# A change to a kernel

A Trainium2 kernel in raw Bass. Each change is traced through the code before it is run; then its result is given, and at the end why.

## The inputs

The reference program's inputs, by name, type and shape:

~~~text
L0_attn_x: float32 [2, 1024, 128]
L0_attn_q_w: float32 [128, 128]
L0_attn_q_b: float32 [128]
L0_attn_k_w: float32 [128, 128]
L0_attn_k_b: float32 [128]
L0_attn_v_w: float32 [128, 128]
L0_attn_v_b: float32 [128]
L0_attn_out_w: float32 [128, 128]
L0_attn_out_b: float32 [128]
L0_attn_proj: float32 [32, 8]
L0_attn_gamma: float32 [128]
L0_attn_beta: float32 [128]
L0_ffn_norm_w: float32 [128]
L0_ffn_wq: float32 [128, 2048]
L0_ffn_keys: float32 [8, 32, 2, 128]
L0_ffn_expert_down: float32 [1024, 128]
L0_ffn_expert_up: float32 [1024, 128]
L1_attn_Wq: float32 [128, 128]
L1_attn_Wk: float32 [128, 128]
L1_attn_Wv: float32 [128, 128]
L1_attn_Wo: float32 [128, 128]
L1_ffn_gate_w: float32 [15, 128]
L1_ffn_fc1_w: float32 [15, 256, 128]
L1_ffn_fc1_b: float32 [15, 256]
L1_ffn_geglu_mult: float32 [15, 128]
L1_ffn_fc2_w: float32 [15, 128, 128]
L1_ffn_fc2_b: float32 [15, 128]
L1_ffn_s_fc1_w: float32 [512, 128]
L1_ffn_s_fc1_b: float32 [512]
L1_ffn_s_geglu_mult: float32 [256]
L1_ffn_s_fc2_w: float32 [128, 256]
L1_ffn_s_fc2_b: float32 [128]
L2_attn_Wq: float32 [2, 128, 128]
L2_attn_Wk: float32 [128, 128]
L2_attn_Wv: float32 [128, 128]
L2_attn_Wo: float32 [128, 256]
L2_ffn_router_weight: float32 [32, 128]
L2_ffn_e_score_bias: float32 [32]
L2_ffn_gate_up_proj: float32 [32, 128, 128]
L2_ffn_down_proj: float32 [32, 128, 64]
L2_ffn_shared_gate_w: float32 [128, 128]
L2_ffn_shared_up_w: float32 [128, 128]
L2_ffn_shared_down_w: float32 [128, 128]
L3_attn_Wq: float32 [128, 1024]
L3_attn_Wk: float32 [128, 1024]
L3_attn_Wv: float32 [128, 1024]
L3_attn_Wg: float32 [128, 1024]
L3_attn_Wa: float32 [128, 16]
L3_attn_ba: float32 [16]
L3_attn_Wo: float32 [1024, 128]
L3_attn_gn_w: float32 [1024]
L3_attn_gn_b: float32 [1024]
L3_ffn_w_gate: float32 [352, 128]
L3_ffn_w_up: float32 [352, 128]
L3_ffn_w_down: float32 [128, 352]
~~~

## The kernel

This version passes the check below. Parts that the changes do not touch are left out, as marked.

~~~python
from contextlib import ExitStack
from itertools import zip_longest
import numpy as np
import concourse.bass as bass
from concourse import mybir
FP32 = mybir.dt.float32
FP32R = mybir.dt.float32r
BF16 = mybir.dt.bfloat16
I32 = mybir.dt.int32
ALU = mybir.AluOpType
ACT = mybir.ActivationFunctionType
AX = mybir.AxisListType
P = 128
B = 2
T = 1024
NT = B * T // P
CT = T // P
GT = 4
NG = NT // GT
LN_EPS = 1e-5
BIG = 1e30
STAGE_COUNTERS = ("""
    pk_tile_in pk_sim pk_sim_out pk_sim_t pk_sim_t_out pk_sim_high pk_sim_low pk_best pk_second pk_cand
    pk_sums pk_sums_out pk_masked pk_paired pk_combined pk_added_out pk_hidden pk_gelu pk_weighted
    pk_product pk_product_out pk_folded pk_scaled pk_rest pk_least pk_added pk_below pk_last_paired pk_last_added
# ... lines 26 to 32 stand in the diff
    fv_k_tok_out fv_state fv_state_new fv_sums_tok fv_attn fv_attn_t fv_attn_t_out fv_out fv_res fv_val fv_var
    fv_std fv_rstd fv_final fv_biased
""", """
# ... lines 36 to 61 left out
        self.sem = sem
        self.base = 1
    def at(self, n):
        return self.base + n
    def passed(self, n):
        self.base += n
class Core:
# ... lines 69 to 80 left out
        self.xnT = self.keep("x_norm_t", [P, NT * P])
# ... lines 82 to 86 left out
        self.ones = self.keep("ones", [P, P])
        self.ones_row = self.ones[0:1, :]
        self.comb_dram = nc.dram_tensor("comb_dram", (PART, B * T), FP32, kind="Internal").ap()
        self.banks = ctx.enter_context(nc.psum_tensor("bank", [P, 8, 512], FP32))
        self.bank = [self.banks[:, i, :] for i in range(8)]
    def keep(self, name, shape, dt=FP32):
        return self.ctx.enter_context(self.nc.sbuf_tensor(name, shape, dt))
# ... lines 94 to 136 left out
class Norm:
    ACT_TILE = GT - 1
# ... lines 139 to 145 left out
        self.xn_ready_act, self.xn_ready = k.counter("xn_ready_act"), k.counter("xn_ready")
        self.transposed, self.copied = k.counter("xn_transposed"), k.counter("xnT_copied")
# ... lines 148 to 169 left out
    def vector(self, dve):
        k, nc, mv, rstd = self.k, self.k.nc, self.k.mv, self.rstd
        self.moments(dve)
        for t in range(NT):
            if t % GT == self.ACT_TILE:
                continue
            nc.vector.tensor_scalar(k.xn[:, t, :], k.x[:, t, :], mv[:, t, 0:1], rstd[:, t:t + 1],
                                    ALU.subtract, ALU.mult).then_inc(self.xn_ready.sem, 1)
    def tensor(self, pe, groups=range(NG)):
        k, nc = self.k, self.k.nc
        for g in groups:
            for j in range(GT):
                t = g * GT + j
                if j == self.ACT_TILE:
                    pe.wait_ge(self.xn_ready_act.sem, self.xn_ready_act.at(g + 1))
# ... lines 185 to 194 left out
    def scales(self, act):
        k, nc = self.k, self.k.nc
        self.roots_of(act)
        for t in range(self.ACT_TILE, NT, GT):
            nc.scalar.activation(k.xn[:, t, :], k.x[:, t, :], ACT.Identity, bias=self.shift[:, t:t + 1],
                                 scale=self.rstd[:, t:t + 1]).then_inc(self.xn_ready_act.sem, 1)
# ... lines 201 to 204 left out
    def passed(self, turn=True, act=NG, dve=NT - NG):
        self.var_ready.passed(self.roots)
        self.std_ready.passed(self.roots)
        self.affine.passed(1)
        self.xn_ready.passed(dve)
        self.xn_ready_act.passed(act)
        self.transposed.passed(NG * turn)
        self.copied.passed(NG * turn)
# ... lines 213 to 246 left out
PK_PAIRS = PK_H // 2
# ... lines 248 to 296 left out
def product_key_ffn(k, pk, load=None):
# ... lines 298 to 309 left out
    with ExitStack() as ctx:
# ... lines 311 to 404 left out
        def _(pe):
# ... lines 406 to 415 left out
            def turn(i, e):
                to = (low_ps, high_ps)[e]
# ... lines 418 to 430 left out
            def hide(i, e):
                if e == 1:
                    pe.wait_ge(gelu.sem, gelu.at(2 * i + 1))
                elif i < NT - 1:
                    pe.wait_ge(sim_t_out.sem, sim_t_out.at(2 * i + 4))
                else:
                    pe.wait_ge(gelu.sem, gelu.at(2 * i))
                for c in range(NCH // 2):
                    at = e * HALF + c * P
                    ins = nc.tensor.matmul(high_ps[:, c * P:(c + 1) * P], pk.down[:, at:at + P],
                                           k.xnT[:, i * P:(i + 1) * P], start=True, stop=True)
                ins.then_inc(hidden.sem, 1)
# ... lines 443 to 454 left out
            def combine_pair(i, c):
# ... lines 456 to 461 left out
                first, last = c == 0, c == PK_PAIRS - 1
# ... lines 463 to 611 left out
        def _(dve):
# ... lines 613 to 644 left out
            def weigh(i, half):
                if half != 1:
                    dve.wait_ge(added_out.sem, added_out.at(i + 1))
                    dve.wait_ge(gelu.sem, gelu.at(2 * i + 2))
                    dve.wait_ge(product.sem, product.at(i))
                else:
                    dve.wait_ge(last_added.sem, last_added.at(1))
                of = slice(0, PK_E) if half is None else half_of(half)
                signal = last_weighted if half == 1 else weighted
                nc.vector.tensor_tensor(weights[:, of], added_sb[:, of], gelus[:, i % 2, of], ALU.mult).then_inc(signal.sem, 1)
            def measure_added(tiles):
                dve.wait_ge(added.sem, added.at(tiles[-1] + 1))
# ... lines 657 to 723 left out
PART = P // 2
# ... lines 725 to 739 left out
class ExpertInputs:
# ... lines 741 to 743 left out
        self.gate = s("gate", [P, m.experts])
# ... lines 745 to 751 left out
    def load(self, sp):
        m = self.m
        units_dram, gate_dram, key_bias_dram, down_bias_dram = self.dram
        sp.dma_start(self.gate[:], gate_dram).then_inc(self.loaded.sem, 16)
# ... lines 756 to 759 left out
        for first, end, part_in in zip([0] + self.ends, self.ends, self.units_in):
            sp.dma_start(self.raw[:, first:end, 0:m.width],
                         units_dram[first:end].rearrange("u p n -> p u n")).then_inc(part_in.sem, 16)
# ... lines 763 to 766 left out
        for sig in self.units_in:
# ... lines 768 to 772 left out
        U = m.units
# ... lines 774 to 777 left out
def experts_ffn(k, ew, load_next=None):
    nc, m, new = k.nc, ew.m, not ew.ready
    ew.ready = True
    inp = ew.inputs
    high, low, small = ew.high, ew.low, ew.small
    raw, gate, key_bias, down_bias = inp.raw, inp.gate, inp.key_bias, inp.down_bias
# ... lines 784 to 794 stand in the diff
    LAG = 4
    HB = LAG + 1
    AHEAD = LAG
    ACT_TILE = GT - 1
# ... lines 799 to 805 stand in the diff
    with ExitStack() as ctx:
        s = lambda name, shape, dt=FP32: k.scratch(ctx, "unit_" + name, shape, dt)
        var, std, rstd, shift = s("var", [P, NT]), s("std", [P, NT]), s("rstd", [P, NT]), s("shift", [P, NT])
        x_high, x_low = s("x_high", [P, NT * P], FP32R), s("x_low", [P, NT * P], FP32R)
        comb_rows, comb = s("comb_rows", [PART, 2, 512]), s("comb", [P, COMB_SLOTS, 512])
        gact, hid = s("gact", [P, 2, 512]), s("hid", [P, HB, 512])
        hid_high, hid_low = s("hid_high", [P, HB, 512], FP32R), s("hid_low", [P, HB, 512], FP32R)
        out_t = s("out_t", [P, 512])
        lg, ex, key = s("logits", [P, NT, E]), s("exp", [P, NT, E]), s("keys", [P, NT, E])
        top = s("top", [P, NT, 8])
        st, r = s("stat", [P, NT]), s("recip", [P, NT])
        tok = s("comb_tok", [P, NT, PART])
# ... lines 818 to 830 stand in the diff
                sp.wait_ge(comb_out.sem, comb_out.at(g + 1))
                sp.dma_start(k.comb_dram[0:C, group_of(g)], comb_rows[0:C, g % 2, :]).then_inc(stored.sem, 16)
            def spread_comb(i):
# ... lines 834 to 836 left out
                if i >= COMB_SLOTS:
                    sp.wait_ge(weighted.sem, weighted.at(i - COMB_SLOTS + 1))
                for h in range(m.halves):
                    rows = slice(h * P // m.halves, (h + 1) * P // m.halves)
                    c = u * m.halves + h
                    sp.dma_start(comb[rows, i % COMB_SLOTS, :], k.comb_dram[c:c + 1, group_of(g)]
                                 .to_broadcast([P // m.halves, 512])).then_inc(comb_in[i % COMB_SLOTS].sem, 16)
            store_comb(0)
            for i in range(ALL):
# ... lines 846 to 851 left out
        def _(pool):
            def leave_low(u):
                pool.wait_ge(w_high.sem, w_high.at(u + 1))
                nc.gpsimd.tensor_tensor(low[:, u, :], raw[:, u, 0:3 * P], high[:, u, :].bitcast(FP32),
                                        ALU.subtract).then_inc(w_low_pool.sem, 1)
            def split_hidden(i):
# ... lines 858 to 865 stand in the diff
            for i in range(ALL):
# ... lines 867 to 875 stand in the diff
                        pe.wait_ge(xn_ready_act.sem, xn_ready_act.at(g + 1))
                    else:
                        pe.wait_ge(xn_ready.sem, xn_ready.at(g * (GT - 1) + j + 1))
                    ins = nc.tensor.transpose(norm_ps[g][:, j * P:(j + 1) * P], k.xn[:, t, :], k.ident[:])
                ins.then_inc(transposed.sem, 1)
            def route(g):
# ... lines 882 to 899 stand in the diff
                    ins = nc.tensor.transpose(comb_t_ps[g][:, j * P:(j + 1) * P], tok[:, g * GT + j, :], k.ident[:])
                ins.then_inc(comb_t.sem, 1)
            def project(to, col, i):
                g, u = divmod(i, U)
                tokens = group_of(g)
                w_hi, w_lo = high[:, u, col:col + P], low[:, u, col:col + P]
                nc.tensor.matmul(to, w_hi, x_high[:, tokens], start=True, stop=False)
                nc.tensor.matmul(to, w_hi, x_low[:, tokens], start=False, stop=False)
# ... lines 908 to 928 stand in the diff
            def project_down(i):
                g, u = divmod(i, U)
# ... lines 931 to 937 stand in the diff
                        nc.tensor.matmul(to, down_bias[0:C, :], comb_rows[0:C, g % 2, :], start=True, stop=False)
                pe.wait_ge(rounded.sem, rounded.at(i + 1))
                w_hi, w_lo = high[:, u, 2 * P:3 * P], low[:, u, 2 * P:3 * P]
                nc.tensor.matmul(to, w_hi, hid_high[:, i % HB, :], start=(u == 0 and not m.biased), stop=False)
                nc.tensor.matmul(to, w_lo, hid_high[:, i % HB, :], start=False, stop=False)
                pe.wait_ge(hidden.sem, hidden.at(i + 1))
                nc.tensor.matmul(to, w_hi, hid_low[:, i % HB, :], start=False, stop=(u == U - 1)).then_inc(down.sem, 1)
            def turn_out(g):
                pe.wait_ge(down_out.sem, down_out.at(g + 1))
                for j in range(GT):
                    ins = nc.tensor.transpose(out_ps[g % 2][:, j * P:(j + 1) * P], out_t[:, j * P:(j + 1) * P], k.ident[:])
                ins.then_inc(turned.sem, 1)
# ... lines 950 to 962 stand in the diff
                if i - 1 in OUT:
                    turn_out(OUT[i - 1])
                if LAG <= i < ALL + LAG:
# ... lines 966 to 971 stand in the diff
                nc.scalar.activation(k.xn[:, t, :], k.x[:, t, :], ACT.Identity, bias=shift[:, t:t + 1],
                                     scale=rstd[:, t:t + 1]).then_inc(xn_ready_act.sem, 1)
            def read_x(g):
                act.wait_ge(transposed.sem, transposed.at(g + 1))
                nc.scalar.copy(k.xnT[:, group_of(g)], norm_ps[g]).then_inc(copied.sem, 1)
                nc.scalar.copy(x_high[:, group_of(g)], norm_ps[g]).then_inc(x_rounded.sem, 1)
            def round_weights(first, end):
# ... lines 979 to 987 stand in the diff
                if g >= 2:
                    act.wait_ge(stored.sem, stored.at(16 * (g - 1)))
                    act.wait_ge(down.sem, down.at(U * (g - 2) + 1))
                nc.scalar.copy(comb_rows[:, g % 2, :], comb_t_ps[g]).then_inc(comb_out.sem, 1)
            def activate(i):
                act.wait_ge(gate_done.sem, gate_done.at(i + 1))
                if i >= 2:
                    act.wait_ge(product.sem, product.at(i - 1))
                b = small[:, i % U, 1:2] if m.biased else 0.0
                nc.scalar.activation(gact[:, i % 2, :], gate_ps[i % 2], m.func, bias=b).then_inc(gated.sem, 1)
            def round_hidden(i):
                act.wait_ge(weighted.sem, weighted.at(i + 1))
                if i >= HB:
                    act.wait_ge(down.sem, down.at(i - HB + 1))
                nc.scalar.copy(hid_high[:, i % HB, :], hid[:, i % HB, :]).then_inc(rounded.sem, 1)
            def read_out(g):
                act.wait_ge(down.sem, down.at(U * (g + 1)))
                if g >= 1:
                    act.wait_ge(turned.sem, turned.at(g))
                nc.scalar.copy(out_t[:], out_ps[g % 2]).then_inc(down_out.sem, 1)
            act.wait_ge(var_ready.sem, var_ready.at(1))
            nc.scalar.activation(std[:], var[:], ACT.Sqrt).then_inc(std_ready.sem, 1)
            round_weights(0, 1)
# ... lines 1011 to 1047 stand in the diff
        def _(dve):
            def normalise(g):
                for t in range(g * GT, g * GT + ACT_TILE):
                    nc.vector.tensor_scalar(k.xn[:, t, :], k.x[:, t, :], k.mv[:, t, 0:1], rstd[:, t:t + 1],
                                            ALU.subtract, ALU.mult).then_inc(xn_ready.sem, 1)
            def leave_x_low(g):
                dve.wait_ge(x_rounded.sem, x_rounded.at(g + 1))
# ... lines 1055 to 1070 stand in the diff
                nc.vector.drain()
# ... lines 1072 to 1078 stand in the diff
                    nc.vector.drain()
            def rank(tiles):
                for t in tiles:
                    nc.vector.max(top[:, t, :], ranked[:, t, :])
                nc.vector.drain()
            def choose(tiles):
                ts, n = slice(tiles[0], tiles[-1] + 1), len(tiles)
                nc.vector.tensor_tensor(key[:, ts, :], ranked[:, ts, :], over(top[:, ts, m.top - 1], n), ALU.is_ge)
                nc.vector.drain()
            def keep(tiles):
                ts = slice(tiles[0], tiles[-1] + 1)
                nc.vector.tensor_tensor(lg[:, ts, :], ex[:, ts, :], key[:, ts, :], ALU.mult)
                nc.vector.drain()
            def total(tiles):
                ts = slice(tiles[0], tiles[-1] + 1)
                nc.vector.tensor_reduce(st[:, ts], lg[:, ts, :], axis=AX.X, op=ALU.add)
                nc.vector.drain()
                if m.biased:
                    nc.vector.tensor_scalar(st[:, ts], st[:, ts], GEGLU_SUM_EPS, 2.0, ALU.add, ALU.mult)
                else:
                    nc.vector.tensor_scalar(st[:, ts], st[:, ts], SWIGLU_SUM_MIN, 2.0, ALU.max, ALU.mult)
                nc.vector.drain()
                nc.vector.reciprocal(r[:, ts], st[:, ts])
                nc.vector.drain()
            def weigh(g):
                ts = slice(g * GT, (g + 1) * GT)
                nc.vector.tensor_tensor(tok[:, ts, 0:E], lg[:, ts, :], over(r[:, ts], GT), ALU.mult).then_inc(comb_ready.sem, 1)
            def leave_low(u):
                dve.wait_ge(w_high.sem, w_high.at(u + 1))
                nc.vector.tensor_tensor(low[:, u, :], raw[:, u, 0:3 * P], high[:, u, :].bitcast(FP32),
                                        ALU.subtract).then_inc(w_low_dve.sem, 1)
            def multiply(i):
                dve.wait_ge(up_done.sem, up_done.at(i + 1))
                dve.wait_ge(gated.sem, gated.at(i + 1))
# ... lines 1113 to 1117 left out
                ins.then_inc(product.sem, 1)
            def hide(i):
# ... lines 1120 to 1122 left out
                if i >= HB:
                    dve.wait_ge(hidden.sem, hidden.at(i - HB + 1))
                if m.biased:
                    ins = nc.vector.scalar_tensor_tensor(hid[:, i % HB, :], product_of(i), small[:, i % U, 2:3],
                                                         comb[:, slot, :], op0=ALU.mult, op1=ALU.mult)
                else:
                    ins = nc.vector.tensor_tensor(hid[:, i % HB, :], product_of(i), comb[:, slot, :], ALU.mult)
                ins.then_inc(weighted.sem, 1)
            def add(g):
                dve.wait_ge(turned.sem, turned.at(g + 1))
                xg = k.x[:, g * GT:(g + 1) * GT, :].rearrange("p t d -> p (t d)")
                nc.vector.tensor_tensor(xg, xg, out_ps[g % 2], ALU.add).then_inc(added.sem, 1)
# ... lines 1135 to 1141 left out
            nc.vector.drain()
            nc.vector.scalar_tensor_tensor(shift[:], k.mv[:, :, 0], -1.0, rstd[:], op0=ALU.mult,
                                           op1=ALU.mult).then_inc(affine.sem, 1)
# ... lines 1145 to 1183 stand in the diff
                    add(OUT[i - 1])
    if new:
# ... lines 1186 to 1194 stand in the diff
    for slot, sig in enumerate(comb_in):
        sig.passed(landed * len(range(slot, ALL, COMB_SLOTS)))
    xn_ready.passed(NT - NG)
    w_high.passed(U * new)
    w_low_pool.passed(POOL_UNITS * new)
    w_low_dve.passed(DVE_UNITS * new)
    for sig in (gate_done, up_done, gated, product, weighted, rounded, hidden, down):
        sig.passed(ALL)
# ... lines 1203 to 1208 left out
def favor_attention(k, a):
# ... lines 1210 to 1217 left out
    H, D, M, G, V, NGR = FV_H, FV_D, FV_M, FV_G, FV_V, FV_GR
    SLOTS = 3
    with ExitStack() as ctx:
# ... lines 1221 to 1240 left out
        bank = k.bank
# ... lines 1242 to 1248 left out
        turned = lambda n: n - n // CT
        ENDS = (4, 8, 12, 14, 16)
        BEGINS = (0,) + ENDS[:-1]
        POOLED = len(ENDS) - 1
        @block.sync
        def _(sp):
            for to, name in loads:
                sp.dma_start(to[:], a[name]).then_inc(loaded.sem, 16)
            for to, name in rows:
                sp.dma_start(to[:], a[name].to_broadcast([P, P])).then_inc(loaded.sem, 16)
        @block.gpsimd
        def _(pool):
# ... lines 1261 to 1266 left out
            def finish(i):
                tiles = slice(BEGINS[i], ENDS[i])
# ... lines 1269 to 1277 left out
                nc.gpsimd.tensor_tensor(k.x[:, tiles, :], k.x[:, tiles, :], xs, ALU.add).then_inc(final.sem, 1)
# ... lines 1279 to 1300 left out
        def _(pe):
            def project(i, g):
                pe.wait_ge(n_.copied.sem, n_.copied.at(max(g, i) + 1))
                if g >= 1:
                    pe.wait_ge(squared.sem, squared.at(2 * g + i - 1))
                nc.tensor.matmul(proj_ps[i][:], qkw[:, i, :], k.xnT[:, group(g)], start=True, stop=True).then_inc(proj.sem, 1)
            def project_values(g):
                pe.wait_ge(n_.copied.sem, n_.copied.at(max(g, 2) + 1))
# ... lines 1309 to 1323 left out
            def turn_keys(n):
                pe.wait_ge(features.sem, features.at(2 * (n // GT) + 2))
                if n >= 1:
                    pe.wait_ge(k_tok_out.sem, k_tok_out.at(turned(n)))
                else:
                    pe.wait_ge(n_.copied.sem, n_.copied.at(NG))
# ... lines 1330 to 1342 left out
            def add_past(n):
                pe.wait_ge(state_new.sem, state_new.at(turned(n)))
# ... lines 1345 to 1348 left out
            def add_tile(n):
                first = n % CT == 0
# ... lines 1351 to 1420 left out
        def _(act):
            def exponentiate(i, g):
                act.wait_ge(maps.sem, maps.at(2 * g + i + 1))
                for j in range(0, NGR, 2):
                    ins = nc.scalar.activation(feats[:, i, j:j + 2, group(g)], k.banks[:, 4 + j:6 + j, :], ACT.Exp,
                                               bias=log_scale[:, 0:1], scale=float(D) ** -0.5)
                ins.then_inc(features.sem, 1)
# ... lines 1428 to 1562 left out
    for sig in (var_ready, std_ready, rstd_ready):
        sig.passed(len(ENDS))
    final.passed(POOLED)
    for sig in (v_ps, v_out):
        sig.passed(NG)
    for sig in (proj, squared, maps, features):
        sig.passed(2 * NG)
    for sig in (scores, masked, sums, sums_out, sums_tok, attn, attn_t, attn_t_out, out, res, val_set):
        sig.passed(NT)
    for sig in (k_tok, k_tok_out, state_ps, state_new):
# ... lines 1573 to 1575 left out
def position_attention(k, a):
# ... lines 1577 to 1579 left out
    loaded, x_t, x_t_out, qkv, qkv_out, prod_ready, weights, weighted, attn_t, attn_t_out, out, added = [
        k.counter(n) for n in names]
    H, D = PO_H, PO_D
    QK = 3
    with ExitStack() as ctx:
# ... lines 1585 to 1593 left out
        bank = k.bank
# ... lines 1595 to 1597 left out
        out_ps = lambda c: bank[2 * B + 1 + c % 2][:, 0:B * P]
# ... lines 1599 to 1606 left out
        def _(pool):
# ... lines 1608 to 1614 left out
            def weigh(c):
                pool.wait_ge(weights.sem, weights.at(c + 1))
                if c >= 2:
                    pool.wait_ge(attn_t.sem, attn_t.at(c - 1))
                nc.gpsimd.tensor_tensor(weighted_v[:, c % 2].rearrange("p a j (h d) -> p a (j h) d", d=D),
                                        sim[:, c % 2].rearrange("p a j h -> p a (j h)").unsqueeze(3)
                                        .to_broadcast([P, B, B * H, D]),
                                        v[:, c % QK].rearrange("p j (h d) -> p (j h) d", d=D).unsqueeze(1)
                                        .to_broadcast([P, B, B * H, D]), ALU.mult).then_inc(weighted.sem, 1)
# ... lines 1624 to 1629 left out
        def _(pe):
            def turn_x(c):
                pe.wait_ge(n_.xn_ready.sem, n_.xn_ready.at(B * (c + 1)))
                if c >= 2:
                    pe.wait_ge(x_t_out.sem, x_t_out.at(c))
                for b, t in enumerate(pair(c)):
                    ins = nc.tensor.transpose(x_ps(c)[:, b * P:(b + 1) * P], k.xn[:, t, :], k.ident[:])
                ins.then_inc(x_t.sem, 1)
# ... lines 1638 to 1674 left out
        def _(act):
            def read_x(c):
                act.wait_ge(x_t.sem, x_t.at(c + 1))
                nc.scalar.copy(xT(c), x_ps(c)).then_inc(x_t_out.sem, 1)
# ... lines 1679 to 1739 left out
    n_.passed(turn=False, act=0, dve=NT)
    loaded.passed(48)
    for sig in (x_t, x_t_out, qkv, qkv_out, prod_ready, weights, weighted, attn_t, attn_t_out, out, added):
# ... lines 1743 to 1746 left out
def rope_attention(k, a):
# ... lines 1748 to 1753 left out
    H, R = RO_H, RO_H + 1
    SCALE = float(P) ** -0.5
    with ExitStack() as ctx:
# ... lines 1757 to 1773 left out
        bank = k.bank
        U = CT * H
# ... lines 1776 to 1788 left out
        def _(pe):
            pe.wait_ge(loaded.sem, loaded.at(80))
            pe.wait_ge(set_up.sem, set_up.at(1))
            with pe.Fori(0, B) as b:
# ... lines 1793 to 1808 left out
                def score(u):
# ... lines 1810 to 1814 left out
                    for i, width in halves(qt):
                        to = bank[2 * (u % 2) + i]
# ... lines 1817 to 1835 left out
                def weigh(u):
# ... lines 1837 to 1871 left out
        def _(act):
            with act.Fori(0, B) as b:
# ... lines 1874 to 1878 left out
                def exponentiate(u):
                    qt, h = divmod(u, H)
                    act.wait_ge(maxed.sem, maxed.at(U * b + u + 1))
                    if u >= 2:
                        act.wait_ge(probs_t.sem, probs_t.at(U * b + u - 1))
                    for i, width in halves(qt):
                        ins = nc.scalar.activation(probs[:, u % 2, i * 512:i * 512 + width], bank[2 * (u % 2) + i][:, 0:width],
                                                   ACT.Exp, bias=nmx[:, u % 2:u % 2 + 1], scale=SCALE,
                                                   accum_out=sums[:, u % 4, i:i + 1])
                    ins.then_inc(exped.sem, 1)
# ... lines 1889 to 1904 left out
        def _(dve):
            dve.wait_ge(loaded.sem, loaded.at(80))
            with dve.Fori(0, B) as b:
# ... lines 1908 to 1947 left out
                def normalise(u):
                    qt, h = divmod(u, H)
                    dve.wait_ge(summed.sem, summed.at(U * b + u + 1))
                    dve.wait_ge(out_t.sem, out_t.at(CT * b + qt))
                    nc.vector.tensor_scalar(o_tok[:, h, :], bank[6][:, 0:P], rec[:, u % 4:u % 4 + 1], None,
                                            ALU.mult).then_inc(normed.sem, 1)
# ... lines 1954 to 1969 left out
    for sig in (x_in, v_ps, v_out):
        sig.passed(B)
    for sig in (proj, turned):
        sig.passed(B * 2 * R)
    for sig in (scores, maxed, exped, probs_t, low_out, summed, normed):
        sig.passed(B * U)
    high_out.passed(B * HIGH)
    for sig in (out_t, out_t_out, out, added):
# ... lines 1978 to 1993 left out
def over(scale):
    return scale.unsqueeze(2).to_broadcast([P, scale.shape[1], F4_BLOCK])
def fp4_round_up(nc, f, x):
    scale, inv, near, step = f.scale[:], f.inv[:], f.near[:], f.step[:]
    nc.vector.tensor_reduce(scale, blocked(x), axis=AX.X, op=ALU.max, apply_absolute_value=True)
# ... lines 1999 to 2018 left out
class Fp4Weights:
# ... lines 2020 to 2031 left out
    def quantise(self):
        k, rows, cols, loaded = self.k, self.rows, self.cols, self.loaded
        nc = k.nc
        rounded, turned = k.counter("f4_rounded"), k.counter("f4_turned")
# ... lines 2036 to 2066 left out
def fp4_ffn(k, f4):
# ... lines 2068 to 2070 left out
    (x_up, x_rounded, x_t, x_copied, products, gated, hidden, h_up, h_rounded, last_rounded, h_t, h_t_out, out, added) = [
        k.counter(n) for n in names]
# ... lines 2073 to 2077 left out
    with ExitStack() as ctx:
# ... lines 2079 to 2084 left out
        unused = s("unused", [P, 1])
        block = ctx.enter_context(nc.Block())
        bank = k.bank
# ... lines 2088 to 2090 left out
        def _(pool):
# ... lines 2092 to 2098 left out
            def round_hidden(i):
                f = f_h[i % 2]
                pool.wait_ge(h_up.sem, h_up.at(i + 1))
                nc.gpsimd.tensor_tensor(f.near[:], f.near[:], f.step[:].bitcast(FP32), ALU.subtract)
                nc.gpsimd.drain()
                if i >= 2:
                    pool.wait_ge(h_t.sem, h_t.at(i - 1))
                nc.gpsimd.tensor_tensor(blocked(hq_of(i)), blocked(f.near[:]), over(f.scale[:]),
                                        ALU.mult).then_inc(h_rounded.sem, 1)
# ... lines 2108 to 2114 left out
        def _(pe):
            def turn_x(g):
                pe.wait_ge(x_rounded.sem, x_rounded.at(g + 1))
                if g >= 1:
                    pe.wait_ge(x_copied.sem, x_copied.at(g))
                for j in range(GT):
                    ins = nc.tensor.transpose(bank[7][:, j * P:(j + 1) * P], k.xn[:, g * GT + j, :], k.ident[:])
                ins.then_inc(x_t.sem, 1)
# ... lines 2123 to 2165 left out
        def _(act):
# ... lines 2167 to 2169 left out
            def gate(i):
# ... lines 2171 to 2200 left out
        def _(dve):
# ... lines 2202 to 2206 left out
            def hide(i):
                for j in range(S):
                    dve.wait_ge(gated.sem, gated.at(S * i + j + 1))
                    nc.vector.tensor_tensor(h[:, j, :], sg[:, j, :], bank[2 + j][:, 0:F4_I],
                                            ALU.mult).then_inc(hidden.sem, 1)
                nc.vector.drain()
                if 2 <= i:
                    dve.wait_ge(h_rounded.sem, h_rounded.at(i - 1))
                fp4_round_up(nc, f_h[i % 2], h[:].rearrange("p s d -> p (s d)")).then_inc(h_up.sem, 1)
# ... lines 2216 to 2245 left out
    n_.passed(turn=False, act=NT - ON_DVE, dve=0)
    for sig in (x_up, x_rounded, x_t, x_copied):
# ... lines 2248 to 2250 left out
    for sig in (h_up, h_t, out, added):
        sig.passed(NS)
    for sig in (products, gated, hidden, h_t_out):
# ... lines 2254 to 2257 left out
def decay_attention(k, a):
    with ExitStack() as outer:
        keep = lambda name, shape, dt=FP32: k.scratch(outer, "de_" + name, shape, dt)
# ... lines 2261 to 2265 left out
    (w_high, w_low), (x_high, x_low) = w_parts, x_parts
    nc.tensor.matmul(to, w_high, x_high, start=True, stop=False)
    nc.tensor.matmul(to, w_high, x_low, start=False, stop=False)
    return nc.tensor.matmul(to, w_low, x_high, start=False, stop=True)
def decay_heads(k, a, x_parts, values, stats):
    nc = k.nc
    D, NP, H = DE_D, DE_PAIRS, DE_H
# ... lines 2273 to 2282 left out
     exponents, exped, weighted, state_ps, states, o_ps_ready, o_out) = [k.counter(n) for n in names]
# ... lines 2284 to 2289 left out
    with ExitStack() as ctx:
# ... lines 2291 to 2296 left out
        ncum, rest, expcum = [s(n, [P, NT, H]) for n in ("ncum", "rest", "expcum")]
        total = s("total", [P, NT, NP])
# ... lines 2299 to 2303 left out
        w_high, w_low = s("w_high", [P, 2, 2 * P], FP32R), s("w_low", [P, 2, 2 * P], FP32R)
# ... lines 2305 to 2310 left out
        st = s("states", [P, B, CT, P])
# ... lines 2312 to 2321 left out
        AHEAD = 4
        block = ctx.enter_context(nc.Block())
        bank = k.bank
# ... lines 2325 to 2553 left out
        def _(act):
# ... lines 2555 to 2559 left out
            def round_weights(p):
                if p >= 2:
                    act.wait_ge(proj.sem, proj.at(2 * NG * (p - 1)))
                nc.scalar.copy(w_high[:, p % 2, :], w[:, p, :]).then_inc(w_high_ready.sem, 1)
# ... lines 2564 to 2652 left out
        def _(dve):
# ... lines 2654 to 2667 left out
            def weigh(n, h):
                if h == 0:
                    dve.wait_ge(scores.sem, scores.at(n + 1))
                dve.wait_ge(exped.sem, exped.at(2 * n + h + 1))
                nc.vector.tensor_tensor(pr[:, n % 2, h, :], score_ps[h][:], ex[:, n % 2, h, :], ALU.mult).then_inc(weighted.sem, 1)
# ... lines 2673 to 2807 left out
    for sig in (wg_high_ready, wg_low_ready, moments, means, var_ready, std_ready):
        sig.passed(1)
    added.passed(NG)
    for sig in (gates_ps, gates, gated, out):
        sig.passed(NG * NP)
    for sig in (x_high, x_low, rows_ps):
        sig.passed(NG)
    for sig in (wv_high_ready, wv_low_ready, logits, absolute, soft, alpha_ready, cum, cols_ready, rest_ready):
        sig.passed(1)
    for sig in (decays, rows_act, rows_dve):
# ... lines 2818 to 2821 left out
    for sig in (v_act, v_dve):
        sig.passed(NT)
    for sig in (w_high_ready, w_low_ready):
        sig.passed(NP)
    for sig in (query_decay, scaled, k_tok, k_tok_out, v_decayed, scores, state_ps, states, o_ps_ready, o_out):
        sig.passed(NU)
    for sig in (proj, half, qk_ready, exponents, exped, weighted):
# ... lines 2829 to 2865 left out
def lay_out(inputs):
# ... lines 2867 to 2886 left out
    gate = np.concatenate([gu[:, :, 0].reshape(16, P, P), f["L2_ffn_shared_gate_w"][None]])
# ... lines 2888 to 2936 left out
~~~

## The check

Each version is built for the chip and then run in the instruction-level simulator with its race detector on. The run must end, and the outputs must be finite and agree with the reference within bounds. A version can fail by a data race, a semaphore race, a deadlock, NaN or inf, wrong values, a read of memory that it has not written, or a refusal by the build. The simulator fills memory that was never written with NaN and refuses most reads of bytes that still belong to an earlier tile.

## Change 1, to the kernel above

~~~diff
--- before.py
+++ after.py
@@ -26,7 +26,7 @@
     pk_last_weighted
 """, """
     route_logits route_shifted route_exp route_comb route_comb_t route_comb_out route_cleared
-    units_high units_low_pool units_low_dve unit_x_high unit_x_low unit_gate unit_up
+    units_high units_low_pool units_low_dve unit_x_high unit_x_low unit_x_low_pool unit_gate unit_up
     unit_gated unit_product unit_weighted unit_rounded unit_hidden unit_down unit_down_out unit_turned unit_added
 """, """
     fv_proj fv_squared fv_maps fv_features fv_v fv_v_out fv_scores fv_masked fv_sums fv_sums_out fv_k_tok
@@ -784,11 +784,11 @@
     E, C, U = m.experts, m.columns, m.units
     names = ("norm_var_ready", "norm_std_ready", "norm_affine", "xn_ready_act", "xn_ready", "xn_transposed", "xnT_copied",
              "route_logits", "route_shifted", "route_exp", "route_comb", "route_comb_t", "route_comb_out", "route_cleared",
-             "units_high", "units_low_pool", "units_low_dve", "unit_x_high", "unit_x_low", "unit_gate", "unit_up",
+             "units_high", "units_low_pool", "units_low_dve", "unit_x_high", "unit_x_low", "unit_x_low_pool", "unit_gate", "unit_up",
              "unit_gated", "unit_product", "unit_weighted", "unit_rounded", "unit_hidden", "unit_down", "unit_down_out",
              "unit_turned", "unit_added", "comb_stored")
     (var_ready, std_ready, affine, xn_ready_act, xn_ready, transposed, copied, logits, shifted, exped, comb_ready, comb_t,
-     comb_out, cleared, w_high, w_low_pool, w_low_dve, x_rounded, x_low_ready, gate_done, up_done, gated, product, weighted,
+     comb_out, cleared, w_high, w_low_pool, w_low_dve, x_rounded, x_low_ready, x_low_pool, gate_done, up_done, gated, product, weighted,
      rounded, hidden, down, down_out, turned, added, stored) = [k.counter(n) for n in names]
     comb_in = [k.counter(n) for n in COMB_IN]
     ALL = U * NG
@@ -799,7 +799,13 @@
     DVE_UNITS = 4
     POOL_UNITS = U - DVE_UNITS
     group_of = lambda g: slice(g * 512, (g + 1) * 512)
-    COMB_T = {U * (g - 1) + U // 2 + 2: g for g in range(1, NG)}
+    LATE = NG // 2
+    TURN_X, ROUTE = {8: 2, 12: 3}, {10: 2, 14: 3}
+    ROUTED = max(ROUTE) + 2
+    LEAVE_X = {10 * g: g for g in range(1, NG)}
+    COMB_T = {6: 1} | {U * (g - 1) + U // 2 + 2: g for g in range(2, NG)}
+    ROUND = {4: (0, 1), 5: (2, 3), 6: (4, 5)} | {i: (i - 1,) for i in range(7, ALL + 1)}
+    HIDE = {4: (0, 1), 5: (2, 3), 6: (4, 5, 6)} | {i: (i,) for i in range(7, ALL)}
     STORE = {U * g - 3: g for g in range(1, NG)}
     OUT = {U * (g + 1) - 1 + LAG: g for g in range(NG)}
     landed = 16 * m.halves
@@ -818,13 +824,13 @@
         unused = s("unused", [P, 2])
         block = ctx.enter_context(nc.Block())
         up_ps, gate_ps, prod_ps, out_ps = k.bank[0:2], k.bank[2:4], k.bank[4:6], k.bank[6:8]
-        norm_ps = k.bank[4:8]
-        first, rest = range(GT), range(GT, NT)
-        logits_ps = [bank[:, 0:len(tiles) * E].rearrange("p (t e) -> p t e", e=E)
-                     for bank, tiles in ((up_ps[1], first), (gate_ps[1], rest))]
-        comb_t_ps = [bank[0:PART, :] for bank in (up_ps[1], out_ps[1], out_ps[0], out_ps[1])]
+        norm_ps = prod_ps + out_ps[1:2] * LATE
+        tiles_of = lambda g: range(g * GT, (g + 1) * GT)
+        late = range(LATE * GT, NT)
+        logits_ps = [bank[:, 0:GT * E].rearrange("p (t e) -> p t e", e=E) for bank in out_ps + out_ps[1:2] * LATE]
+        comb_t_ps = [out_ps[g % 2][0:PART, :] for g in range(NG)]
         over = lambda a, n: a.unsqueeze(2).to_broadcast([P, n, E])
-        product_of = lambda i: hid[:, i, :] if i < AHEAD else prod_ps[i % 2]
+        product_of = lambda i: hid[:, i, :] if i < HB else prod_ps[i % 2]
         @block.sync
         def _(sp):
             def store_comb(g):
@@ -858,8 +864,12 @@
                 pool.wait_ge(rounded.sem, rounded.at(i + 1))
                 nc.gpsimd.tensor_tensor(hid_low[:, i % HB, :], hid[:, i % HB, :], hid_high[:, i % HB, :].bitcast(FP32),
                                         ALU.subtract).then_inc(hidden.sem, 1)
+            def leave_x_low(g):
+                pool.wait_ge(x_rounded.sem, x_rounded.at(g + 1))
+                nc.gpsimd.tensor_tensor(x_low[:, group_of(g)], k.xnT[:, group_of(g)], x_high[:, group_of(g)].bitcast(FP32),
+                                        ALU.subtract).then_inc(x_low_pool.sem, 1)
             nc.gpsimd.memset(tok[:], 0.0).then_inc(cleared.sem, 1)
-            EARLY = POOL_UNITS // 2
+            EARLY = POOL_UNITS - LAG
             if new:
                 for u in range(EARLY):
                     leave_low(u)
@@ -867,9 +877,15 @@
                 if new and EARLY + i < POOL_UNITS:
                     leave_low(EARLY + i)
                 split_hidden(i)
+                if i in LEAVE_X:
+                    leave_x_low(LEAVE_X[i])
         @block.tensor
         def _(pe):
             def turn_x(g):
+                if g == LATE:
+                    pe.wait_ge(comb_out.sem, comb_out.at(LATE))
+                if g > LATE:
+                    pe.wait_ge(shifted.sem, shifted.at(g))
                 for j in range(GT):
                     t = g * GT + j
                     if j == ACT_TILE:
@@ -882,18 +898,13 @@
                 if g == 0 and new:
                     pe.wait_ge(inp.loaded.sem, inp.loaded.at(16 * inp.loads))
                 pe.wait_ge(copied.sem, copied.at(g + 1))
-                for j in range(GT):
-                    t = g * GT + j
-                    to = logits_ps[0][:, j, :] if g == 0 else logits_ps[1][:, t - GT, :]
-                    ins = nc.tensor.matmul(to, k.xnT[:, t * P:(t + 1) * P], gate[:], start=True, stop=True)
-                if g in (0, NG - 1):
-                    ins.then_inc(logits.sem, 1)
+                if g >= LATE:
+                    pe.wait_ge(x_rounded.sem, x_rounded.at(g + 1))
+                for j, t in enumerate(tiles_of(g)):
+                    ins = nc.tensor.matmul(logits_ps[g][:, j, :], k.xnT[:, t * P:(t + 1) * P], gate[:], start=True, stop=True)
+                ins.then_inc(logits.sem, 1)
             def turn_comb(g):
                 pe.wait_ge(comb_ready.sem, comb_ready.at(g + 1))
-                if g == 0:
-                    pe.wait_ge(shifted.sem, shifted.at(1))
-                if g == 1:
-                    pe.wait_ge(x_low_ready.sem, x_low_ready.at(NG))
                 if g >= 2:
                     pe.wait_ge(added.sem, added.at(g - 1))
                 for j in range(GT):
@@ -908,21 +919,19 @@
                 return nc.tensor.matmul(to, w_lo, x_high[:, tokens], start=False, stop=True)
             def project_gate(i):
                 g, u = divmod(i, U)
-                if u == 0:
-                    pe.wait_ge(x_low_ready.sem, x_low_ready.at(g + 1))
+                if i == 0:
+                    pe.wait_ge(x_low_ready.sem, x_low_ready.at(1))
+                elif u == 0:
+                    pe.wait_ge(x_low_pool.sem, x_low_pool.at(g))
                 if new and g == 0:
                     if u < POOL_UNITS:
                         pe.wait_ge(w_low_pool.sem, w_low_pool.at(u + 1))
                     else:
                         pe.wait_ge(w_low_dve.sem, w_low_dve.at(u - POOL_UNITS + 1))
-                if i == 1:
-                    pe.wait_ge(shifted.sem, shifted.at(2))
                 if i >= 2:
                     pe.wait_ge(gated.sem, gated.at(i - 1))
                 project(gate_ps[i % 2], P, i).then_inc(gate_done.sem, 1)
             def project_up(i):
-                if i == 1:
-                    pe.wait_ge(comb_out.sem, comb_out.at(1))
                 if i >= 2:
                     pe.wait_ge(product.sem, product.at(i - 1))
                 project(up_ps[i % 2], 0, i).then_inc(up_done.sem, 1)
@@ -931,7 +940,8 @@
                 to = out_ps[g % 2]
                 if u == 0:
                     pe.wait_ge(comb_out.sem, comb_out.at(g + 1))
-                    pe.wait_ge(x_low_ready.sem, x_low_ready.at(NG))
+                    if g == 1:
+                        pe.wait_ge(shifted.sem, shifted.at(NG))
                     if g >= 2:
                         pe.wait_ge(added.sem, added.at(g - 1))
                     if m.biased:
@@ -950,13 +960,13 @@
             turn_x(0)
             turn_x(1)
             route(0)
-            turn_x(2)
+            project_gate(0)
             route(1)
-            turn_x(3)
-            route(2)
-            route(3)
+            project_up(0)
+            project_gate(1)
+            project_up(1)
             turn_comb(0)
-            for i in range(ALL + LAG + 2):
+            for i in range(2, ALL + LAG + 2):
                 if i < ALL:
                     project_gate(i)
                     project_up(i)
@@ -966,6 +976,10 @@
                     project_down(i - LAG)
                 if i in COMB_T:
                     turn_comb(COMB_T[i])
+                if i in TURN_X:
+                    turn_x(TURN_X[i])
+                if i in ROUTE:
+                    route(ROUTE[i])
         @block.scalar
         def _(act):
             def normalise(t):
@@ -979,9 +993,9 @@
                 for u in range(first, end if new else first):
                     act.wait_ge(inp.part_of(u).sem, inp.part_of(u).at(16))
                     nc.scalar.copy(high[:, u, :], raw[:, u, 0:3 * P]).then_inc(w_high.sem, 1)
-            def exponentiate(half, tiles):
+            def exponentiate(shifts, tiles):
                 ts = slice(tiles[0], tiles[-1] + 1)
-                act.wait_ge(shifted.sem, shifted.at(half + 1))
+                act.wait_ge(shifted.sem, shifted.at(shifts))
                 nc.scalar.activation(ex[:, ts, :], lg[:, ts, :], ACT.Exp).then_inc(exped.sem, 1)
             def read_comb(g):
                 act.wait_ge(comb_t.sem, comb_t.at(g + 1))
@@ -1011,37 +1025,44 @@
             act.wait_ge(affine.sem, affine.at(1))
             normalise(ACT_TILE)
             normalise(GT + ACT_TILE)
+            round_weights(1, 2)
             read_x(0)
             nc.scalar.activation(unused[:, 0:1], k.ones[:, 0:1], ACT.Exp)
-            normalise(2 * GT + ACT_TILE)
+            exponentiate(1, tiles_of(0))
             read_x(1)
-            normalise(3 * GT + ACT_TILE)
-            exponentiate(0, first)
-            read_x(2)
-            read_x(3)
-            round_weights(1, 4)
-            read_comb(0)
-            exponentiate(1, rest)
+            round_weights(2, 3)
+            exponentiate(2, tiles_of(1))
             nc.scalar.activation(unused[:, 1:2], k.ones[:, 0:1], m.func)
             if m.biased and new:
                 act.wait_ge(inp.units_in[LOADS - 1].sem, inp.units_in[LOADS - 1].at(16))
                 nc.scalar.copy(small[:], raw[:, :, 3 * P:3 * P + 3])
                 nc.scalar.drain()
             activate(0)
-            round_weights(4, 6)
+            round_weights(3, 5)
             activate(1)
+            read_comb(0)
+            round_weights(5, 6)
+            activate(2)
             round_weights(6, 8)
-            for i in range(2, AHEAD):
-                activate(i)
-            for i in range(1, ALL + LAG + 1):
-                if AHEAD <= i < ALL:
+            activate(3)
+            round_weights(8, 10)
+            for i in range(AHEAD, ALL + LAG + 1):
+                if i < ALL:
                     activate(i)
-                if new and 8 <= i + 7 < U:
-                    round_weights(i + 7, i + 8)
-                if i - 1 < ALL:
-                    round_hidden(i - 1)
+                if new and i + 6 < U:
+                    round_weights(i + 6, i + 7)
+                for j in ROUND.get(i, ()):
+                    round_hidden(j)
                 if i in COMB_T:
                     read_comb(COMB_T[i])
+                if i + 1 in TURN_X:
+                    normalise(TURN_X[i + 1] * GT + ACT_TILE)
+                if i - 1 in TURN_X:
+                    read_x(TURN_X[i - 1])
+                if i == ROUTED:
+                    nc.scalar.activation(unused[:, 0:1], k.ones[:, 0:1], ACT.Exp)
+                    exponentiate(NG, late)
+                    nc.scalar.activation(unused[:, 1:2], k.ones[:, 0:1], m.func)
                 if i in OUT:
                     read_out(OUT[i])
         @block.vector
@@ -1055,16 +1076,16 @@
                 nc.vector.tensor_tensor(x_low[:, group_of(g)], norm_ps[g], x_high[:, group_of(g)].bitcast(FP32),
                                         ALU.subtract).then_inc(x_low_ready.sem, 1)
             ranked = ex if key_bias is None else key
-            def shift_logits(half, tiles):
+            def shift_logits(g):
+                ts = slice(g * GT, (g + 1) * GT)
+                dve.wait_ge(logits.sem, logits.at(g + 1))
+                nc.vector.tensor_reduce(st[:, ts], logits_ps[g], axis=AX.X, op=ALU.max)
+                nc.vector.drain()
+                nc.vector.tensor_tensor(lg[:, ts, :], logits_ps[g], over(st[:, ts], GT),
+                                        ALU.subtract).then_inc(shifted.sem, 1)
+            def scale_probabilities(exps, tiles):
                 ts, n = slice(tiles[0], tiles[-1] + 1), len(tiles)
-                dve.wait_ge(logits.sem, logits.at(half + 1))
-                nc.vector.tensor_reduce(st[:, ts], logits_ps[half], axis=AX.X, op=ALU.max)
-                nc.vector.drain()
-                nc.vector.tensor_tensor(lg[:, ts, :], logits_ps[half], over(st[:, ts], n),
-                                        ALU.subtract).then_inc(shifted.sem, 1)
-            def scale_probabilities(half, tiles):
-                ts, n = slice(tiles[0], tiles[-1] + 1), len(tiles)
-                dve.wait_ge(exped.sem, exped.at(half + 1))
+                dve.wait_ge(exped.sem, exped.at(exps))
                 nc.vector.tensor_reduce(st[:, ts], ex[:, ts, :], axis=AX.X, op=ALU.add)
                 nc.vector.drain()
                 nc.vector.reciprocal(r[:, ts], st[:, ts])
@@ -1072,7 +1093,7 @@
                 nc.vector.tensor_tensor(ex[:, ts, :], ex[:, ts, :], over(r[:, ts], n), ALU.mult)
                 nc.vector.drain()
                 if key_bias is not None:
-                    if new and half == 0:
+                    if new and exps == 1:
                         dve.wait_ge(inp.loaded.sem, inp.loaded.at(16 * inp.loads))
                     nc.vector.tensor_tensor(key[:, ts, :], ex[:, ts, :], key_bias[:].unsqueeze(1).to_broadcast([P, n, E]),
                                             ALU.add)
@@ -1145,39 +1166,46 @@
             normalise(0)
             normalise(1)
             leave_x_low(0)
-            normalise(2)
-            shift_logits(0, first)
-            leave_x_low(1)
-            normalise(3)
-            scale_probabilities(0, first)
+            shift_logits(0)
+            scale_probabilities(1, tiles_of(0))
+            shift_logits(1)
             dve.wait_ge(cleared.sem, cleared.at(1))
             nc.vector.memset(tok[:, :, E:C], 0.5)
-            rank(first)
-            choose(first)
-            keep(first)
-            total(first)
+            rank(tiles_of(0))
+            choose(tiles_of(0))
+            keep(tiles_of(0))
+            total(tiles_of(0))
             weigh(0)
-            leave_x_low(2)
-            leave_x_low(3)
-            shift_logits(1, rest)
             for i in range(ALL + LAG + 2):
                 if i < ALL:
                     multiply(i)
                 if i == 0:
-                    scale_probabilities(1, rest)
+                    scale_probabilities(2, tiles_of(1))
                 if i == 1:
-                    rank(rest)
+                    rank(tiles_of(1))
                 if i == 2:
-                    choose(rest)
-                    keep(rest)
+                    choose(tiles_of(1))
+                    keep(tiles_of(1))
                 if i == 3:
-                    total(rest)
-                if 1 <= i < AHEAD:
-                    hide(i - 1)
-                if AHEAD - 1 <= i < ALL:
-                    hide(i)
-                if i in (4, 5, 6):
-                    weigh(i - 3)
+                    total(tiles_of(1))
+                    weigh(1)
+                for j in HIDE.get(i, ()):
+                    hide(j)
+                if i + 1 in TURN_X:
+                    normalise(TURN_X[i + 1])
+                if i - 1 in ROUTE:
+                    shift_logits(ROUTE[i - 1])
+                if i == ROUTED + 1:
+                    scale_probabilities(3, late)
+                if i == ROUTED + 2:
+                    rank(late)
+                if i == ROUTED + 3:
+                    choose(late)
+                    keep(late)
+                if i == ROUTED + 4:
+                    total(late)
+                if i in (ROUTED + 5, ROUTED + 6):
+                    weigh(LATE + i - ROUTED - 5)
                 if new and POOL_UNITS - 6 <= i < U - 6:
                     leave_low(i + 6)
                 if i - 1 in OUT:
@@ -1186,9 +1214,10 @@
         inp.used()
     for sig in (var_ready, std_ready, affine, cleared):
         sig.passed(1)
-    for sig in (logits, shifted, exped):
-        sig.passed(2)
-    for sig in (xn_ready_act, transposed, copied, x_rounded, x_low_ready, comb_ready, comb_t, comb_out, down_out, turned,
+    x_low_ready.passed(1)
+    x_low_pool.passed(NG - 1)
+    exped.passed(LATE + 1)
+    for sig in (logits, shifted, xn_ready_act, transposed, copied, x_rounded, comb_ready, comb_t, comb_out, down_out, turned,
                 added):
         sig.passed(NG)
     stored.passed(16 * NG)
~~~

### Trace

1. Hunks, in order.
 - Counter `unit_x_low_pool` is added to the stage list, `names` and the unpacking.
 - Constants: LATE=2, TURN_X={8:2,12:3}, ROUTE={10:2,14:3}, ROUTED=16, LEAVE_X={10:1,20:2,30:3}, new COMB_T, ROUND, HIDE. Their keys fit a unit count U, whose line is left out (the U of `m.units`; 17 by the 16+1 stack in `lay_out` is likely for one layer).
 - Banks: norm_ps = banks 4,5,7,7; logits_ps = 6,7,7,7; comb_t_ps = 6,7,6,7. `product_of` uses `hid` for i<HB=5 instead of i<AHEAD=4.
 - Pool: `leave_x_low` from SBUF; EARLY = POOL_UNITS-4.
 - PE: new waits in `turn_x` and `route`, removed ones in `turn_comb`, `project_gate`, `project_up`; a changed one in `project_down`; new prologue and loop.
 - ACT and DVE: reordered prologues and loops.
 - End: `passed` counts.

2. PE prologue: transposes 0 to bank 4, 1 to bank 5; route(0) to bank 6; project_gate(0) to bank 2; route(1) to bank 7; project_up(0) bank 0; gate(1) bank 3; up(1) bank 1; turn_comb(0) to bank 6. Up and gate banks no longer hold logits or combs, so the removed waits `shifted.at(2)` and `comb_out.at(1)` had nothing left to guard. turn_comb(0) overwrites bank 6 after logits 0: `comb_ready.at(1)` comes from weigh(0) on DVE, after shift_logits(0), whose result passed through ACT's exp wait on `shifted` and back through `exped`. Ordered.

3. Could the prologue deadlock? gate(0) needs `x_low_ready.at(1)`: DVE leave_x_low(0) after x_rounded 1, after ACT read_x(0). It also needs w_low_pool 1: Pool's leave_low(0) after round_weights(0,1). ACT then does exponentiate(1), needing shift_logits(0), needing route(0), needing copied 1. Fine. read_x(1) needs turn_x(1), issued earlier. route(1) needs copied 2: given. DVE scale_probabilities(1) needs exped 1, given. shift_logits(1) needs logits 2, from route(1), behind gate(0) only, which needs w_low 1. ACT exponentiate(2) follows. gate(1) needs w_low_pool 2, from round_weights(1,2), early. The inputs' DMA waits do not depend on PE. Closed.

4. ACT middle: activate(0), round_weights(3,5), activate(1), read_comb(0). activate(1) needs gate(1). read_comb(0) needs turn_comb(0), behind up(1), which has no wait at i<2. activate(2) needs gate(2): `gated.at(1)`, w_low 3 from high 3 (round 2,3). activate(2) itself waits `product.at(1)`: multiply(0) after gated 1 and up 1. activate(3) needs w_low 4 (high 4, round 3..5). Up(3) needs product 2. Loop i=4: activate(4), round_weights(10,11). Pool: EARLY = POOL_UNITS-4; with U=17, POOL_UNITS=13, EARLY=9: Pool waits high 9 before its split loop. High 9 is made by round_weights(8,10), after activate(3): before any round_hidden. Good. Pool loop i: leave_low(9+i), i<4, needs high 10+i: for i=0 round_weights(8,10); i=1 needs high 11 by ACT i=4. Then split_hidden(0) needs rounded 1. Fine.

5. ACT i=4 after activate(4): round_hidden(0),(1). weighted 2: DVE hide at i=4, after multiply(4), which needs gated 5 = activate(4), just issued, and up(4). gate(4) needs w_low_pool 5, early. hide(j) waits on comb (left out lines), needing store_comb(0), which needs comb_out 1: read_comb(0) done. PE at i=4 runs gate(4), up(4), then project_down(0) needing comb_out 1 and rounded 1 and hidden 1. rounded 1 is ACT i=4; hidden 1 is Pool, after leave_low(9) (high 10: done). PE cannot pass i=4 until then; of PE's trip i=4, ACT activate(4) needed only gate(4). Good. At i=5 PE: gate(5), up(5), then down(1): hidden 2 needs Pool leave_low(10) (high 11, ACT i=4). i=6: down(2) needs rounded 3, ACT i=5 round_hidden(2,3), DVE HIDE 5 = (2,3) after multiply(5). gate(6) is ahead of down(2). Fine.

6. HIDE and HB: hid has 5 slots. multiply(i) for i<5 writes hid[i] presumably (left out lines use `product_of`). HIDE 6=(4,5,6): hide(5) writes slot 0 with `hidden.at(1)`: Pool's split(0) after rounded 1, done at ACT i=4. hide(6) writes slot 1: hidden 2, rounded 2, done. hide(4) reads and writes slot 4 in place. But product banks: multiply(5) writes bank 5, multiply(6) writes bank 4; multiply(7) is after hide(5) in DVE program order, which alone does not order the two; hide(6), with lines left out, stands between. At i=5 bank 5 held norm 1, last read by ACT read_x(1): formerly also DVE. ACT exponentiate(2) and activates follow read_x(1), and multiply waits on gated from ACT: ordered. Is multiply(4) writing `prod_ps[0]`? With `product_of` it writes hid[4], whose slot is first used there. Product write and hide read in the same DVE: multiply(6) to bank 4 followed by hide(6); hide(4), hide(5) lie between; for i≥7 multiply(i), hide(i) are adjacent, as multiply(4),hide(4) were before. Lines between (1120-1122 left out) likely hold a wait or a drain; not settled by print.

7. ROUND: 6:(4,5), 7:(6,), i:(i-1). round_hidden(4),(5) at i=6 need weighted 6: DVE at i=6 after multiply(6), needs gated 7 = activate(6), same ACT iteration earlier. round_hidden(5) writes hid_high slot 0: `down.at(1)`: PE i=4. hid_high slot 0 is also read by Pool split(0): hide(5) waited hidden 1, and weighted 6 carries it. hid_low slot 0 written by split(5): rounded 6 carries down 1. Count: last ROUND key ALL gives ALL-1; HIDE covers to ALL-1. down(i-4) at PE i=6 is 2, needs rounded 3. Good.

8. Comb turns. COMB_T {6:1, ...}: g=2 at U+U//2+2, g=3 at 2U+U//2+2. For U=17: 27, 44. weigh(1) at DVE i=3; turn_comb(1) to bank 7 at PE i=6, overwriting logits 1: comb_ready 2 implies the read. Then ACT read_comb(1) at i=6, after round_hidden(4,5). PE at i=6 issues down(2) and turn_comb(1), with needs of ACT at i≤5. Good. turn_x(2) at PE i=8 to bank 7: `comb_out.at(2)` waits read_comb(1). Good. ACT read_comb(1) `g>=2` waits do not apply.

9. turn_x(2) needs xn 2: ACT normalise(2*4+3) at i+1=8, i=7; DVE normalise(2) at i=7. xn_ready.at(2*3+j+1) = 7..9, DVE issued 0,1 first (6): right. read_x(2) at ACT i=9. Route(2) at PE i=10 to bank 7: `x_rounded.at(3)` orders after both ACT reads. DVE shift_logits(2) at i=11: logits 3. turn_x(3) at PE i=12: `shifted.at(3)`. ACT read_x(3) at i=13, route(3) at PE i=14 with x_rounded 4, DVE shift_logits(3) at i=15. LATE norm bank's x_low reads come from k.xnT on Pool: `leave_x_low` waits x_rounded g+1; xnT copied is earlier on ACT than x_high, both ACT in order; does x_rounded's increment imply the xnT copy landed? ACT is strict FIFO by the Trainium skill; the semaphore of the later ACT instruction counts completion of a later one. GpSimd waits on x_rounded, which the second copy raises. The queue completes in order for that use. For the simulator's detector a later compute instruction's increment covers the same engine's earlier compute, as `turn_comb` relying on one DVE increment does; the passing kernel's final-transpose increments rest on PE only, where order is stated.

10. Could PE stall ACT in cycles here? At PE i=10 route(2) needs ACT i=9's read_x(2), which needs PE i=8. ACT i=9 first has round_hidden(8): weighted 9, DVE i=8, gated 9. Good. At DVE i=11, shift_logits(2) after multiply(11), hide(11); logits 3 from PE i=10. Hide at DVE i=10 does not need it. PE i=12 turn_x(3) needs shifted 3 (DVE i=11) and xn (ACT i=11). DVE normalise(3) at i=11 comes before shift_logits. ACT i=13 read_x(3) needs PE i=12. PE i=14 route(3) needs ACT i=13. DVE i=15 needs PE i=14. ACT i=16: exponentiate(NG=4) needs shifted 4, DVE i=15. DVE i=17: scale_probabilities(3) needs exped 3, ACT i=16. ACT i=16's activate(16), round_hidden(15) need multiply(15), hide(15): before. Good.

11. Bank 7 next: project_down for g=1,u=0 at down index U, PE i=U+4=21: `shifted.at(NG)` and comb_out 2. Writes bank 7 after shift_logits(3). The earlier late users are finished. Bank 6: down(0) at PE i=4 waits comb_out 1. turn_out(0) is at PE i=OUT+1 = U+3+... OUT={20:0,...} for U=17; turn_comb(2) at 27 uses bank 6 with `added.at(1)`: DVE add at i=21. Good. turn_comb(3) at 44 bank 7: added 2: DVE i=38. For a smaller U, such as 16, ROUTED=16 and down(U) at i=20 still clears 15; `OUT` at 19. The other layer fits too.

12. Late weigh: ROUTED+5=21 gives g=2, 22 gives g=3, before COMB_T 27. STORE={U*g-3}: 14: g=1, 31, 48; comb_out 3 at ACT 27. read_comb(2) waits stored 16 and down U*0+1. Good. lg for late tiles: shift_logits writes; `st` late slices are rewritten by scale after; choose and keep per range. DVE activity between iterations does not touch `key`,`ex` late slices.

13. x_low for g=1: Pool i=10 after split_hidden(10); PE gate(U) at i=17 waits x_low_pool 1. Pool split(10) needs rounded 11, at ACT i=11. g=2 at Pool i=20 → needs x_rounded 3; gate(34). split(20) needs rounded 21 at ACT 21; PE not at 34. g=3 at 30 → gate(51). With U=16 gates at 32 and 48: fine. Operand legality: all SBUF, FP32 with a bitcast FP32R operand, output `x_low` FP32R, as DVE wrote before; Pool already writes hid_low as FP32R.

14. DVE leave_low: `POOL_UNITS-6 <= i < U-6` gives leave_low(i+6) at i=7 for 13, needs high 14; ACT's round_weights(i+6,i+7) at i=7 makes unit 13 (high 14). DVE i=7 follows hide(7) and normalise(2); ACT i=7 does activate(7) then the rounding, so no cycle. At i=10 unit 16 needs ACT i=10: high 17. gate(13) at PE i=13 is later. The rounding covers 10..16 from i=4; prologue covers 0..9. With U=17 w_high totals 17. Pool leave_low(12) needs high 13, ACT i=6; Pool i=3 split(3) after it needs rounded 4. PE down(3) at i=7 needs hidden 4: ACT i=6 reaches round_weights(12,13) after activate(6), gate(6) on PE i=6. No cycle. Pool i=2: high 12, ACT i=5; ACT i=6 round_hidden(5) needs hide(5), needs hidden 1 only. Hide(6) needs hidden 2 (Pool i=1, high 11). Good.

15. LOADS wait before activate(0) (biased) involves only DMA. DVE multiply(0) before scale_probabilities(2): exped 2 comes from ACT before. Does raw's reuse matter? `inp.used()` is after the block. comb_in slots: lines left out. In `new` False, the calls skip weights; counters `U*new` agree.

16. `passed`: x_low_ready 1 increment (only g=0 on DVE). x_low_pool 3. exped LATE+1 = 3: exponentiates at 1, 2 and NG waits, 3 calls. logits 4, shifted 4. xn_ready 12. transposed, copied 4. All agree. Stage list holds `unit_x_low_pool`, so `k.counter` finds it; the semaphore total grows by one against a count the print does not show; the Trainium skill gives 256 per core.

17. Accumulation bits on bank 6: down(0) group starts with start=True, after comb reads. turn_comb's transposes use fp32. On bank 7, route(2)'s four matmuls each start=True without accumulation: safe. Groups open in bank 7 between i=8 and 15 are none, since down of g=1 starts at 20 or 21. Bank 6's open group (i=4..20) meets no other writer: turn_comb(1), turn_x and route use bank 7. Bank collisions: DVE reading bank 7 logits against PE turn_x(3): `shifted.at(3)`. shift_logits(1) on bank 7 against PE turn_comb(1): ordered. ACT table functions are reloaded by the compiler.

18. Activation `read_comb(1)` at i=6 and g=1's first hide at i=17, with STORE at 14: fine. A short DVE chain, choose(late) with `ranked` = ex or key: rank at i+2 follows drains. total's drain precedes weigh(1) at i=3.

19. Weighing: every bank handover traces to a wait. The riskiest new access is turn_x(2) into bank 7, closed by `pe.wait_ge(comb_out.sem, comb_out.at(LATE))`, and the down group there, closed by `shifted.at(NG)`. What remains open is the left-out body of `multiply` and `hide`, and the value of U. A pass is the forecast.

Verdict before the run: it passes the check (chance of passing: 80 in 100).

### Result

The version passed the check. It also gave the right result on a Trainium2 chip.

## Why change 1 passed

A near version deadlocked:

~~~text
DeadlockException: Deadlock detected!
simulate(): machine quiescent with 29 timeline(s) still parked — deadlock:
  core 0 I-10091: parked on SemWait { wait: SyncWait { sync_type: semaphore, id: 145, ant_name: Some("pk_weighted__or__unit_rounded__or__fv_out__or__dg_v_dve"), wait_mode: sem_ge_imm, wait_value: Some(50), wait_reg: None }, receive_overhead_ns: 35 }
  core 0 I-10323: parked on SemWait { wait: SyncWait { sync_type: semaphore, id: 145, ant_name: Some("pk_weighted__or__unit_rounded__or__fv_out__or__dg_v_dve"), wait_mode: sem_ge_imm, wait_value: Some(50), wait_reg: None }, receive_overhead_ns: 29 }
[cut]
~~~

From that version to this one:

~~~diff
--- before.py
+++ after.py
@@ -805,4 +805,5 @@
     LEAVE_X = {10 * g: g for g in range(1, NG)}
     COMB_T = {6: 1} | {U * (g - 1) + U // 2 + 2: g for g in range(2, NG)}
+    ROUND = {4: (0, 1), 5: (2, 3), 6: (4, 5)} | {i: (i - 1,) for i in range(7, ALL + 1)}
     HIDE = {4: (0, 1), 5: (2, 3), 6: (4, 5, 6)} | {i: (i,) for i in range(7, ALL)}
     STORE = {U * g - 3: g for g in range(1, NG)}
@@ -869,5 +870,5 @@
                                         ALU.subtract).then_inc(x_low_pool.sem, 1)
             nc.gpsimd.memset(tok[:], 0.0).then_inc(cleared.sem, 1)
-            EARLY = POOL_UNITS // 2
+            EARLY = POOL_UNITS - LAG
             if new:
                 for u in range(EARLY):
@@ -1043,14 +1044,14 @@
             round_weights(5, 6)
             activate(2)
-            round_weights(6, 7)
+            round_weights(6, 8)
             activate(3)
-            round_weights(7, 8)
-            for i in range(1, ALL + LAG + 1):
-                if AHEAD <= i < ALL:
+            round_weights(8, 10)
+            for i in range(AHEAD, ALL + LAG + 1):
+                if i < ALL:
                     activate(i)
-                if new and 8 <= i + 7 < U:
-                    round_weights(i + 7, i + 8)
-                if i - 1 < ALL:
-                    round_hidden(i - 1)
+                if new and i + 6 < U:
+                    round_weights(i + 6, i + 7)
+                for j in ROUND.get(i, ()):
+                    round_hidden(j)
                 if i in COMB_T:
                     read_comb(COMB_T[i])
~~~

The easiest place to break is the order of ACT against DVE at unit 4. `HIDE` makes DVE issue `hide(0)` only at i=4, after `multiply(4)`, which waits `gated.at(5)`, the increment of `activate(4)`. ACT must therefore issue `activate(4)` before any `round_hidden`, since `round_hidden(0)` waits `weighted.at(1)` from `hide(0)`. `ROUND` does this: its first key is 4, and in the loop `activate(i)` comes ahead of `for j in ROUND.get(i, ())`.

The near version had the same `HIDE` but ran `round_hidden(i - 1)` from i=1. ACT then stopped at `weighted.at(1)` with `activate(4)` still ahead of it, while DVE stopped at `gated.at(5)`: a cycle. The two printed instructions wait for the semaphore that `unit_rounded` shares with counters of other stages to reach 50. They are likely Pool's `split_hidden(0)` and PE's `project_down(0)`, which both wait `rounded.at(1)`. The ACT and DVE waits fall in the cut part. The rule, from the code, is that an in-order engine must not wait on a result that needs its own later instruction.

The old `round_hidden(i - 1)` was safe in the passing kernel because `if 1 <= i < AHEAD:` let DVE issue `hide(0)` at i=1, needing only `gated.at(2)`. The `EARLY` change does not bear on this cycle; it was not run alone.

The trace in hindsight. Step 16 is false where it says that the semaphore total grows by one: the name in the message joins the 19th counter of several stages, so stages share semaphores by position, and the unit list grows from 23 names to 24 while the `pk_` list already has 30. Step 5 decided it: `weighted` 2 comes from DVE at i=4 after `multiply(4)`, which needs gated 5, given by `activate(4)` earlier in the same ACT iteration. Step 7 repeats the check for i=6, with gated 7 from `activate(6)`.

Steps 5, 6, 11 and 14 lean on left-out parts: the comb wait in `hide`, the body of `multiply` and the value 17 for U. Step 9 infers completion order from ScalarE's strict FIFO, which is more than the Trainium skill says of that engine. The simulator pass shows no race was reported there; the right result on the chip does not prove that order.

To carry over. When a change delays the step that feeds an in-order engine's wait, list what that delayed step and the steps ahead of it on its own engine wait for, and check that the waiting engine issues it before the wait, starting with the first trips of the loop.
